# A change to a kernel

A Trainium2 kernel in raw Bass. Each change is traced through the code before it is run; then its result is given, and at the end why.

## The inputs

From the reference program:

~~~python
kernel_name = 'mk_adj_ffn_d1_adj_r2_e482e7'
~~~

The reference program's inputs, by name, type and shape:

~~~text
x: float32 [16, 512, 128]
adj: float32 [512, 512]
L0_gnn_W1: float32 [128, 128]
L0_gnn_b1: float32 [128]
L0_gnn_W2: float32 [128, 128]
L0_gnn_b2: float32 [128]
L0_ffn_W1: float32 [128, 512]
L0_ffn_b1: float32 [512]
L0_ffn_Wg: float32 [512, 8]
L0_ffn_bg: float32 [8]
L0_ffn_Wd: float32 [8, 512, 128]
L0_ffn_bd: float32 [8, 128]
~~~

## The kernel

This version passes the check below. Parts that the changes do not touch are left out, as marked.

~~~python
from contextlib import ExitStack
import concourse.bass as bass
import concourse.mybir as mybir
F32 = mybir.dt.float32
I32 = mybir.dt.int32
ALU = mybir.AluOpType
ACT = mybir.ActivationFunctionType
AX = mybir.AxisListType.X
P = 128
N = 512
NC = N // P
class Order:
    def __init__(self, engine, sem):
        self.engine, self.sem, self.n = engine, sem, 0
    def then(self, instruction):
        instruction.then_inc(self.sem, 1)
        self.n += 1
        self.engine.wait_ge(self.sem, self.n)
    def lag(self, instruction):
        instruction.then_inc(self.sem, 1)
        self.n += 1
        if self.n > 1:
            self.engine.wait_ge(self.sem, self.n - 1)
    def plain(self, instruction):
        instruction.then_inc(self.sem, 1)
        self.n += 1
        return self.n
    def upto(self, number):
        self.engine.wait_ge(self.sem, number)
    def settle(self):
        self.engine.wait_ge(self.sem, self.n)
    def restart(self):
        self.engine.sem_clear(self.sem)
        self.n = 0
class Mem:
    def __init__(self, nc, ctx, prefix=""):
        self.nc, self.ctx, self.prefix = nc, ctx, prefix
    def sb(self, name, shape, dtype=F32):
        return self.ctx.enter_context(self.nc.sbuf_tensor(self.prefix + name, shape, dtype))
    def ps(self, name, shape, dtype=F32):
        return self.ctx.enter_context(self.nc.psum_tensor(self.prefix + name, shape, dtype))
    def sem(self, name):
        return self.ctx.enter_context(self.nc.semaphore(self.prefix + name))
def constants(nc, G):
    with ExitStack() as ctx:
        M = Mem(nc, ctx)
# ... lines 47 to 50 left out
        conv = M.sem("converted")
        block = ctx.enter_context(nc.Block())
        @block.gpsimd
        def _(pool):
            nc.gpsimd.iota(ramp[:], [[1, N]], base=0, channel_multiplier=0).then_inc(iota_done, 1)
            nc.gpsimd.iota(rowi[:], [[P, NC]], base=0, channel_multiplier=1).then_inc(iota_done, 1)
            pool.wait_ge(ident_zero, 1)
            nc.gpsimd.affine_select(out=G.ident[:], in_=G.ident[:], compare_op=ALU.not_equal, fill=1.0,
                                    base=0, pattern=[[-1, P]], channel_multiplier=1).then_inc(ident_done, 1)
            pool.wait_ge(ident_done, 1)
        @block.vector
        def _(dve):
            nc.vector.memset(G.ident[:], 0.0).then_inc(ident_zero, 1)
            nc.vector.memset(G.ones[:], 1.0).then_inc(ones_done, 1)
            nc.vector.memset(G.V[:], 0.0).then_inc(ones_done, 1)
            dve.wait_ge(ones_done, 2)
            dve.wait_ge(iota_done, 2)
            nc.vector.tensor_copy(G.colnum[:], ramp[:]).then_inc(conv, 1)
            nc.vector.tensor_copy(G.rownum[:], rowi[:]).then_inc(conv, 1)
# ... lines 70 to 77 stand in the diff
        A = G.A
        dg = M.sb("dg", [P, NC, P])
        s = M.sb("small", [P, 10, NC])
        cs = M.ps("cs", [P, NC])
        rb = M.ps("rb", [P, N])
        tr = M.ps("tr", [P, NC, N])
        loaded, dchain = M.sem("adj_loaded"), M.sem("dve_order")
# ... lines 85 to 87 left out
        block = ctx.enter_context(nc.Block())
        rs, dd, deg, pos, inv, y, t, y2, dr = (s[:, i, :] for i in range(9))
        @block.sync
        def _(sp):
            sp.dma_start(A[:], adj.rearrange("(c p) n -> p c n", p=P)).then_inc(loaded, 16)
        @block.tensor
        def _(pe):
# ... lines 95 to 109 left out
        def _(act):
            act.wait_ge(dsq, 1)
            nc.scalar.activation(y, inv, ACT.Sqrt).then_inc(rooted, 1)
        @block.vector
        def _(dve):
# ... lines 115 to 139 left out
            dve.sem_inc(diag_ready, 1)
            dve.wait_ge(bcast, 1)
            for c in range(NC):
# ... lines 143 to 145 left out
                o.then(nc.vector.scalar_tensor_tensor(dcc, G.ident[:], dr[:, c:c + 1], dcc, ALU.mult, ALU.add))
            dve.sem_inc(scaled, 1)
            dve.wait_ge(transposed, 1)
            for c in range(NC):
# ... lines 150 to 399 stand in the diff
class Leaf:
    def __init__(self, M):
        f = lambda n, *shape: M.sb("leaf_" + n, [1, *shape])
        self.d, self.e2, self.am, self.nb = f("d", LEAF), f("e2", LEAF), f("am", LEAF), f("nb", LEAF)
# ... lines 404 to 406 left out
        self.w, self.pick, self.pw = f("w", 3, LEAF), f("pick", 3, LEAF), f("pw", LEAF)
        self.s, self.half, self.minus = f("s", 16), f("half", 2), f("minus", 2)
        self.tm, self.track, self.sign = f("tm", 2), f("track", 64, 2), f("sign", 2)
# ... lines 410 to 418 stand in the diff
    order.then(g.memset(Lf.bb[:], TINY))
    order.then(g.memset(Lf.w[:], 0.0))
    order.then(g.memset(Lf.pick[:], 0.0))
    order.then(g.memset(Lf.track[:], 1.0))
    order.then(g.memset(Lf.track[:, :, 1], 0.0))
# ... lines 424 to 430 stand in the diff
    d, e2, w, pick, pw, s = Lf.d, Lf.e2, Lf.w, Lf.pick, Lf.pw, Lf.s
    tt, ts = nc.gpsimd.tensor_tensor, nc.gpsimd.tensor_scalar
    then = order.then
    flag, dlt, h, rt, ab, wi, sg, f1 = (s[:, i:i + 1] for i in range(8))
    half, mone = Lf.half[:, 0:1], Lf.minus[:, 0:1]
# ... lines 436 to 464 left out
    first, mu = Lf.tm[:, 0:1], Lf.tm[:, 1:2]
# ... lines 466 to 470 left out
    am, nb, bb, q, qi, gam, p = Lf.am, Lf.nb, Lf.bb, Lf.q, Lf.qi, Lf.gam, Lf.p
# ... lines 472 to 490 left out
def leaf_finish(nc, G, order):
    Lf = G.leaf
    tt, ts = nc.gpsimd.tensor_tensor, nc.gpsimd.tensor_scalar
    then = order.then
    a, b = Lf.track[:, :, 0], Lf.track[:, :, 1]
    then(ts(b, b, -1.0, Lf.d[:, 0:1], ALU.mult, ALU.add))
    then(tt(a, a, b, ALU.mult))
    then(ts(a, a, 0.0, 2.0, ALU.is_ge, ALU.mult))
    then(ts(a, a, -1.0, None, ALU.add))
    for width in (32, 16, 8, 4, 2, 1):
        then(tt(Lf.track[:, 0:width, 0], Lf.track[:, 0:width, 0], Lf.track[:, width:2 * width, 0], ALU.mult))
    then(ts(Lf.sign[:, 0:1], Lf.s[:, 0:1], -2.0, 1.0, ALU.mult, ALU.add))
    then(tt(Lf.sign[:, 0:1], Lf.sign[:, 0:1], Lf.track[:, 0:1, 0], ALU.mult))
HALF = P // 2
MID = N // 2
POINTS = 15
GROUPS = N // HALF
LANES = GROUPS * POINTS
GRID = HALF * LANES
PASSES = 3
TURN = 32
# ... lines 512 to 514 left out
SUM_ROWS = 4
PAIR_ROWS = 2 * SUM_ROWS
STEPS = 8
def eigenvalues(nc, G):
    with ExitStack() as ctx:
        M = Mem(nc, ctx, "ev_")
        v = nc.vector
        BF = mybir.dt.bfloat16
# ... lines 523 to 525 left out
        sgn = M.sb("sgn", [P, 2, TURN + 1, LANES], BF)
# ... lines 527 to 530 left out
        lo = M.sb("lo", [P, GROUPS])
# ... lines 532 to 536 left out
        sc = M.sb("sc", [P, LANES])
# ... lines 538 to 542 left out
        part = M.sb("part", [P, LANES // 2])
# ... lines 544 to 553 left out
        order_s = M.sem("order")
# ... lines 555 to 562 left out
        block = ctx.enter_context(nc.Block())
        top, bottom = slice(0, HALF), slice(HALF, P)
        flat = lambda a: a.rearrange("p g j -> p (g j)")
# ... lines 566 to 746 left out
        M = Mem(nc, ctx, "vec_")
# ... lines 748 to 761 left out
        part = M.sb("part", [P, N])
# ... lines 763 to 769 left out
        order_s, chain_s = M.sem("order"), M.sem("chain")
        pick_s, max_s, total_s, root_s = M.sem("pick_s"), M.sem("max_s"), M.sem("total_s"), M.sem("root_s")
        block = ctx.enter_context(nc.Block())
# ... lines 773 to 775 left out
        def _(pe):
            pe.wait_ge(pick_s, 1)
            nc.tensor.matmul(lmax[:], G.ones[:], pick[:], start=True, stop=True).then_inc(max_s, 1)
        @block.scalar
        def _(act):
            act.wait_ge(total_s, 1)
            nc.scalar.activation(inv, total, ACT.Sqrt).then_inc(root_s, 1)
# ... lines 783 to 932 left out
        M = Mem(nc, ctx, "bt_")
        v, V, Y = nc.vector, G.V, G.U
# ... lines 935 to 946 left out
        order_s, root_in, rooted = M.sem("order"), M.sem("root_in"), M.sem("rooted")
        y_ready, scaled_s = M.sem("y_ready"), M.sem("scaled")
        pe_s, dve_s = M.sem("pe_done"), M.sem("dve_done")
        block = ctx.enter_context(nc.Block())
        levels = 6
        @block.scalar
        def _(act):
            act.wait_ge(root_in, 1)
            nc.scalar.activation(rt[:], G.tau_b[:], ACT.Sqrt).then_inc(rooted, 1)
# ... lines 956 to 1057 left out
D = 128
# ... lines 1059 to 1061 left out
    mean, var, root, rec, tmp = (st[:, i, 0:rows] for i in range(5))
    wide = lambda a: a.unsqueeze(2).broadcast_to([P, rows, D])
# ... lines 1064 to 1085 left out
def graph_layer(nc, G):
    with ExitStack() as ctx:
        M = Mem(nc, ctx, "gnn_")
# ... lines 1089 to 1096 left out
        py = M.ps("py", [P, 2, N])
        order_s, root_in, rooted = M.sem("order"), M.sem("root_in"), M.sem("rooted")
        f_s, agg_s, a_s, h_s, hr_s, o_s, of_s = (M.sem(n) for n in
            ("f_ready", "agg_ready", "agg_copied", "h_ready", "h_copied", "o_ready", "o_copied"))
        y_s, yf_s = M.sem("y_ready"), M.sem("y_added")
        block = ctx.enter_context(nc.Block())
        GB = N // D
# ... lines 1104 to 1129 left out
        def _(act):
            with act.Fori(0, B) as t:
                act.wait_ge(root_in, t + 1)
                nc.scalar.activation(st[:, 2, :], st[:, 1, :], ACT.Sqrt).then_inc(rooted, 1)
                act.wait_ge(agg_s, t + 1)
                nc.scalar.copy(aT[:], pagg[:]).then_inc(a_s, 1)
                act.wait_ge(h_s, t + 1)
                nc.scalar.activation(hT[:], ph[:], ACT.Relu, bias=G.gb1[:]).then_inc(hr_s, 1)
        @block.vector
        def _(dve):
            dve.wait_ge(G.x_loaded, 16 * NC)
            dve.wait_ge(G.w_loaded, 16 * G.n_loads)
            with dve.Fori(0, B) as t:
                o = Order(dve, order_s)
                o.restart()
                xb = X[:, :, bass.ds(t, 1), :].rearrange("p c b d -> p c (b d)")
# ... lines 1146 to 1153 left out
            for c in range(NC):
                for q in range(B // GB):
                    dve.wait_ge(y_s, i + 1)
                    xs = X[:, c, q * GB:(q + 1) * GB, :].rearrange("p b d -> p (b d)")
# ... lines 1158 to 1161 left out
E = 8
def expert_layer(nc, G, out):
    with ExitStack() as ctx:
        M = Mem(nc, ctx, "ffn_")
# ... lines 1166 to 1174 left out
        sel = M.sb("sel", [P, NC, E])
# ... lines 1176 to 1179 left out
        pT, pH, pB = M.ps("pT", [P, N]), M.ps("pH", [P, 2, N]), M.ps("pB", [P, NC, D])
        pL = pT[:, 0:NC * E].rearrange("p (c e) -> p c e", c=NC)
# ... lines 1182 to 1188 stand in the diff
        @block.tensor
        def _(pe):
            with pe.Fori(0, B) as t:
# ... lines 1192 to 1196 left out
                for j in range(JH):
                    if j > 1:
                        pe.wait_ge(S["h_copied"], t * JH + j - 1)
                    nc.tensor.matmul(pH[:, j % 2, :], G.fW1[:, j * P:(j + 1) * P], xT[:], start=True,
                                     stop=True).then_inc(S["h_ready"], 1)
# ... lines 1202 to 1225 left out
        def _(act):
            with act.Fori(0, B) as t:
                act.wait_ge(root_in, t + 1)
                nc.scalar.activation(st[:, 2, :], st[:, 1, :], ACT.Sqrt).then_inc(rooted, 1)
                act.wait_ge(S["xT_ready"], t + 1)
                nc.scalar.copy(xT[:], pT[:]).then_inc(S["xT_copied"], 1)
                for j in range(JH):
                    act.wait_ge(S["h_ready"], t * JH + j + 1)
                    nc.scalar.activation(hT[:, j, :], pH[:, j % 2, :], ACT.Gelu, bias=G.fb1[:, j:j + 1]).then_inc(S["h_copied"], 1)
                act.wait_ge(S["exp_in"], t + 1)
                nc.scalar.activation(ex[:], lg[:], ACT.Exp).then_inc(S["exp_done"], 1)
                act.wait_ge(S["wT_ready"], t + 1)
# ... lines 1238 to 1244 stand in the diff
                xb = X[:, :, bass.ds(t, 1), :].rearrange("p c b d -> p c (b d)")
                return normalise_stages(nc, o, lambda: dve.wait_ge(rooted, t + 1), lambda: dve.sem_inc(root_in, 1),
                                        xb, f[:], sq[:], st, NC)
            def batch(t, stages):
                top, den, pm, m2 = (mx[:, i, :] for i in range(4))
# ... lines 1250 to 1253 left out
                dve.sem_inc(S["exp_in"], 1)
# ... lines 1255 to 1263 left out
                dve.sem_inc(S["w_ready"], 1)
                xc = lambda c: X[:, c, bass.ds(t, 1), :].rearrange("p b d -> p (b d)")
                for c in range(NC):
# ... lines 1267 to 1271 left out
                    dve.sem_inc(S["y_taken"], 1)
                    if c < len(stages):
                        stages[c]()
                        if c == len(stages) - 1:
                            dve.sem_inc(S["f_ready"], 1)
                dve.wait_ge(S["bias_ready"], t + 1)
                for c in range(NC):
                    o.then(v.tensor_tensor(xc(c), acc[:, c, :], pB[:, c, :], ALU.add))
                dve.sem_inc(S["finished"], 1)
            dve.sem_inc(S["y_taken"], 2)
            for stage in layernorm(0, o):
                stage()
            dve.sem_inc(S["f_ready"], 1)
            with dve.Fori(0, B - 1) as t:
# ... lines 1286 to 1293 stand in the diff
            with sp.Fori(0, B) as t:
                sp.wait_ge(S["finished"], t + 1)
                sp.dma_start(out_v[:, bass.ds(t, 1), :, :].rearrange("p b c d -> p (b c) d"),
                             X[:, :, bass.ds(t, 1), :].rearrange("p c b d -> p c (b d)")).then_inc(S["stored"], 16)
            sp.wait_ge(S["stored"], 16 * B)
def load_everything(nc, G, x, gW1, gb1, gW2, gb2, fW1, fb1, fWg, fbg, fWd, fbd):
    block_ctx = ExitStack()
    with block_ctx as ctx:
        block = ctx.enter_context(nc.Block())
        @block.sync
        def _(sp):
# ... lines 1305 to 1323 left out
def build(nc, x, adj, gW1, gb1, gW2, gb2, fW1, fb1, fWg, fbg, fWd, fbd, out):
    with ExitStack() as ctx:
        M = Mem(nc, ctx)
        G = Globals()
        G.ident = M.sb("ident", [P, P])
        G.ones = M.sb("ones", [P, P])
        G.colnum = M.sb("colnum", [P, N])
        G.rownum = M.sb("rownum", [P, NC])
        G.rowprev = M.sb("rowprev", [P, NC])
        G.rowprev2 = M.sb("rowprev2", [P, NC])
        G.V = M.sb("V", [P, NC, N])
        G.d_b = M.sb("d_b", [P, N])
        G.e_b = M.sb("e_b", [P, N])
# ... lines 1337 to 1345 stand in the diff
        G.fb1, G.fWg, G.fbg, G.fbd = M.sb("fb1", [P, NC]), M.sb("fWg", [P, NC, E]), M.sb("fbg", [P, E]), M.sb("fbd", [E, D])
# ... lines 1347 to 1354 stand in the diff
        load_everything(nc, G, x, gW1, gb1, gW2, gb2, fW1, fb1, fWg, fbg, fWd, fbd)
        back_transform(nc, G)
# ... lines 1357 to 1360 left out
def kernel(**inputs):
# ... lines 1362 to 1367 left out
    for name in _INS:
        a = _np.ascontiguousarray(inputs[name])
        arrays[f"in_{name}"] = a
        args.append(nc.dram_tensor(f"in_{name}", a.shape, _mybir.dt.from_np(a.dtype), kind="ExternalInput").ap())
# ... lines 1372 to 1375 left out
~~~

## The check

Each version is built for the chip and then run in the instruction-level simulator with its race detector on. The run must end, and the outputs must be finite and agree with the reference within bounds. A version can fail by a data race, a semaphore race, a deadlock, NaN or inf, wrong values, a read of memory that it has not written, or a refusal by the build. The simulator fills memory that was never written with NaN and refuses most reads of bytes that still belong to an earlier tile.

## Change 1, to the kernel above

~~~diff
--- before.py
+++ after.py
@@ -70,8 +70,7 @@
             dve.wait_ge(conv, 2)
             nc.vector.tensor_scalar(G.rowprev[:], G.rownum[:], -1.0, None, ALU.add).then_inc(conv, 1)
             nc.vector.tensor_scalar(G.rowprev2[:], G.rownum[:], -2.0, None, ALU.add).then_inc(conv, 1)
-            nc.vector.memset(G.Apad[:, :, N:], 0.0).then_inc(conv, 1)
-            dve.wait_ge(conv, 5)
+            dve.wait_ge(conv, 4)
 def normalised_laplacian(nc, G, adj):
     with ExitStack() as ctx:
         M = Mem(nc, ctx)
@@ -150,250 +149,343 @@
                 o.then(nc.vector.tensor_tensor(A[:, c, :], A[:, c, :], tr[:, c, :], ALU.add))
                 o.then(nc.vector.tensor_scalar(A[:, c, :], A[:, c, :], 0.5, None, ALU.mult))
 NB_PANEL = 8
-FILL_NORM, FILL_COLUMN = 2560, 3072
-def householder(nc, G, b):
-    W = NC - b
-    j0, NB = b * P, N - b * P
-    nb, panels = NB_PANEL, P // NB_PANEL
-    mid = j0 + (W // 2) * P
-    parts = [(j0, mid), (mid, N)] if W > 1 else [(j0, N)]
-    np_ = len(parts)
-    A, ident, ones, rownum, rowprev = G.A, G.ident, G.ones, G.rownum, G.rowprev
+COLUMNS = N - 1
+NUDGE = 1e-11
+FILL_DOTS, FILL_NEXT, FILL_PANEL = 1024, 1024, 1024
+def shape_of(k):
+    return (k + 1) // P, NC - (k + 1) // P, (k + 1) % P
+def parts_of(w0):
+    W = NC - w0
+    mid = (w0 + W // 2) * P
+    return [(w0 * P, mid), (mid, N)] if W > 1 else [(w0 * P, N)]
+def tridiagonalise(nc, G):
+    nb = NB_PANEL
+    A, ident, ones = G.A, G.ident, G.ones
     with ExitStack() as ctx:
-        M = Mem(nc, ctx, f"h{b}_")
-        panel = M.sb("panel", [P, W, 3, nb])
-        panelT = M.sb("panelT", [2 * nb, 2, NB])
-        vpad = M.sb("vpad", [P, W, 32])
-        before = M.sb("before", [P, 1])
-        xs = M.sb("xs", [P, 3, W])
-        signed = M.sb("signed", [P, W])
-        toh = M.sb("toh", [P, W])
-        g = M.sb("g", [P, W])
-        vm = M.sb("vm", [P, W])
-        tp = M.sb("tp", [P, 2, W])
-        onehot = M.sb("onehot", [P, 2, W])
-        below = M.sb("below", [P, 2, W])
-        mv1 = M.sb("mv1", [P, 2, W + 1])
-        mv2 = M.sb("mv2", [P, 3, 2, W])
-        T = M.sb("T", [P, 2, W, 2 * nb])
-        C = M.sb("C", [P, 2, W, 2 * nb])
-        cd = M.sb("cd", [P, 2, 2 * nb])
-        cor = M.sb("cor", [P, 2, W])
+        M = Mem(nc, ctx, "h_")
+        VW = M.sb("VW", [P, NC, 2, 2 * nb])
+        panelT = M.sb("panelT", [2 * nb, 2, N])
+        vp = M.sb("vp", [P, NC, 32])
+        junk = M.sb("junk", [P, 2, NC])
+        mvn = M.sb("mvn", [P, 2])
+        mvd = M.sb("mvd", [P, 3])
+        below = M.sb("below", [P, P, NC])
+        pivot = M.sb("pivot", [P, P, NC])
+        xtm = M.sb("xtm", [P, NC])
+        rym = M.sb("rym", [P, NC])
+        y = M.sb("y", [P, NC])
+        a_col = M.sb("a_col", [P, NC])
+        m1 = M.sb("m1", [P, NC])
+        m2 = M.sb("m2", [P, NC])
+        C = M.sb("C", [P, 2, NC, 2 * nb])
+        cor = M.sb("cor", [P, 2, NC])
         rows = M.sb("rows", [P, N])
-        sel = M.sb("sel", [P, 1])
+        zr = M.sb("zr", [P, 2 * nb])
+        sel = M.sb("sel", [P, NC])
+        guard = M.sb("guard", [P, 1])
         zeros = M.sb("zeros", [P, N], mybir.dt.bfloat16)
-        sa = M.sb("sa", [P, 2])
-        pd = M.sb("pd", [P, 3])
         sc = M.sb("sc", [P, 12])
-        upd = M.ps("upd", [P, W, N])
-        trp = M.ps("trp", [P, 2, N])
+        sg, root, rcp, tw, den, r, op, c0, c1, c2, z1, hh = (sc[:, i:i + 1] for i in range(12))
+        z2 = M.sb("z2", [P, 1])
+        trailing = M.ps("trailing", [P, NC - 1, N])
         prow = M.ps("prow", [P, 2, N])
-        psd, ps2 = trp[:, 0, 0:4 * W * nb], trp[:, 0, 4 * W * nb:4 * W * nb + 6 * W]
-        pcol, ps1 = trp[:, 1, 0:W], trp[:, 1, W:W + 2 * (W + 1)]
-        names = ("dve_order", "setup", "mv1_ready", "sums_ready", "norm_in", "norm_ready", "v_ready", "products_ready",
-                 "rows_ready", "rows_copied", "panel_sums_ready", "pcol_ready", "mv2_ready", "dots_ready",
-                 "panel_full", "transposed", "transposes_copied", "updates_ready", "A_updated",
-                 "stored")
-        names += (("leaf_order",) if LEAF_SWEEPS[b] else ())
+        dve_bank, norm_bank, z_bank = M.ps("dve_bank", [P, N]), M.ps("norm_bank", [P, N]), M.ps("z_bank", [P, N])
+        pcol, pd = dve_bank[:, 0:NC], dve_bank[:, NC:NC + 2]
+        nrm = norm_bank[:, 0:2]
+        zz, pdw = z_bank[:, 0:4 * nb].rearrange("p (a j) -> p a j", a=2), z_bank[:, 4 * nb:4 * nb + 3]
+        upd = lambda i: trailing[:, i - 1, :] if i else prow[:, 1, :]
+        spare = trailing[:, NC - 2, :]
+        names = ("dve_order", "act_order", "setup", "first_entry", "first_sum", "first_stored", "x_ready", "norm_in",
+                 "norm_ready", "root_ready", "scalars_ready", "v_ready", "rows_ready", "rows_copied", "zrow_ready",
+                 "zrow_copied", "z_ready", "pcol_ready", "dots_in", "dots_ready", "w_dots_ready", "dots_taken", "h_ready", "w_ready",
+                 "transposed", "transposes_copied", "updates_ready", "A_updated", "leaf_order")
         S = {n: M.sem(n) for n in names}
-        root, rcp, twice, sgn, sig, den, tau, htau, v1, k1, h = (sc[:, i:i + 1] for i in range(11))
         block = ctx.enter_context(nc.Block())
+        panels = [k for k in range(COLUMNS) if k % nb == nb - 1 and k + 1 < COLUMNS]
+        ended = lambda k: k // nb
+        parts_before = [0]
+        for k in range(COLUMNS):
+            parts_before.append(parts_before[-1] + (2 if shape_of(k)[1] > 2 else 0))
+        z_before = [0]
+        zrow_before = [0]
+        for k in range(COLUMNS):
+            z_before.append(z_before[-1] + (1 if k % nb else 0))
+            zrow_before.append(zrow_before[-1] + (1 if k % nb and shape_of(k)[1] > 2 else 0))
+        adds_before = {}
+        adds = 0
+        for k in panels:
+            adds_before[k] = adds
+            adds += len(parts_of(shape_of(k + 1)[0]))
         def keep_clock(columns):
             while columns > 0:
                 n = min(columns, N)
-                nc.tensor.matmul(upd[:, 0, 0:n], zeros[:, 0:P], zeros[:, 0:n], start=True, stop=True)
+                nc.tensor.matmul(spare[:, 0:n], zeros[:, 0:P], zeros[:, 0:n], start=True, stop=True)
                 columns -= n
         @block.tensor
         def _(pe):
+            mm = nc.tensor.matmul
+            def end_of_panel(k):
+                w1 = shape_of(k + 1)[0]
+                pe.wait_ge(S["w_ready"], k + 1)
+                for half in range(2):
+                    for i in range(w1, NC):
+                        last = nc.tensor.transpose(prow[0:2 * nb, half, i * P:(i + 1) * P],
+                                                   VW[:, i, half, :], ident[:])
+                    last.then_inc(S["transposed"], 1)
+                keep_clock(FILL_PANEL)
+                pe.wait_ge(S["transposes_copied"], 2 * (ended(k) + 1))
+                for i in range(w1, NC):
+                    last = mm(upd(i)[:, w1 * P:N], panelT[:, 0, i * P:(i + 1) * P], panelT[:, 1, w1 * P:N],
+                              start=True, stop=True)
+                    last.then_inc(S["updates_ready"], 1)
+            pe.wait_ge(S["first_entry"], 1)
+            mm(pdw[:, 0:1], ones[:], mvd[:, 0:1], start=True, stop=True).then_inc(S["first_sum"], 1)
             pe.wait_ge(S["setup"], 1)
-            with pe.Fori(0, panels) as q:
-                for t in range(nb):
-                    s = q * nb + t
-                    pe.wait_ge(S["mv1_ready"], s + 1)
-                    nc.tensor.matmul(ps1, ones[:], mv1[:].rearrange("p a c -> p (a c)"),
-                                     start=True, stop=True).then_inc(S["sums_ready"], 1)
-                    keep_clock(FILL_NORM)
-                    pe.wait_ge(S["v_ready"], s + 1)
+            for k in range(COLUMNS):
+                w0, W, p = shape_of(k)
+                n = 2 * (k % nb)
+                parts = parts_of(w0)
+                VWn, WVn = VW[:, :, 0, 0:n], VW[:, :, 1, 0:n]
+                def norm():
+                    pe.wait_ge(S["norm_in"], k + 1)
+                    mm(nrm, ones[:], mvn[:], start=True, stop=True).then_inc(S["norm_ready"], 1)
+                def pivot_row():
+                    return mm(zz[:, 1, 0:n], ident[:, p:p + 1].broadcast_to([P, P]), WVn[:, w0, :],
+                              start=True, stop=True)
+                def updated(part):
+                    if n == 0 and k:
+                        pe.wait_ge(S["A_updated"], adds_before[k - 1] + part + 1)
+                pe.wait_ge(S["x_ready"], k + 1)
+                if n == 0:
+                    norm()
+                    if k:
+                        end_of_panel(k - 1)
+                if W > 2:
                     for part, (lo, hi) in enumerate(parts):
+                        updated(part)
                         for i in range(W):
-                            last = nc.tensor.matmul(prow[32 * i:32 * i + 32, part, lo:hi], vpad[:, i, :],
-                                                    A[:, b + i, lo:hi], start=True, stop=True)
+                            last = mm(prow[32 * i:32 * i + 32, part, lo:hi], vp[:, w0 + i, :], A[:, w0 + i, lo:hi],
+                                      start=True, stop=True)
                         last.then_inc(S["rows_ready"], 1)
-                        if part == 0:
-                            pe.wait_ge(S["products_ready"], s + 1)
-                            nc.tensor.matmul(psd, ones[:], T[:].rearrange("p g w j -> p (g w j)"),
-                                             start=True, stop=True).then_inc(S["panel_sums_ready"], 1)
+                        if n and part == 0:
+                            norm()
+                    if n:
+                        pe.wait_ge(S["rows_copied"], parts_before[k] + 1)
+                        pe.wait_ge(S["w_ready"], k)
+                        for i in range(W):
+                            last = mm(prow[32 * i:32 * i + 32, 0, 0:n], vp[:, w0 + i, :], WVn[:, w0 + i, :],
+                                      start=True, stop=True)
+                        last.then_inc(S["zrow_ready"], 1)
+                        pe.wait_ge(S["dots_taken"], k)
+                        pivot_row()
                     for part, (lo, hi) in enumerate(parts):
-                        pe.wait_ge(S["rows_copied"], np_ * s + part + 1)
+                        pe.wait_ge(S["rows_copied"], parts_before[k] + part + 1)
+                        if n and part:
+                            pe.wait_ge(S["zrow_copied"], zrow_before[k] + 1)
+                            mm(zz[:, 0, 0:n], sel[:, W - 1:W].broadcast_to([P, P]), zr[:, 0:n],
+                               start=True, stop=True).then_inc(S["z_ready"], 1)
                         for c in range(lo // P, hi // P):
-                            last = nc.tensor.matmul(pcol[:, c - b:c - b + 1], rows[:, c * P:(c + 1) * P], sel[:],
-                                                    start=True, stop=True)
+                            last = mm(pcol[:, c:c + 1], rows[:, c * P:(c + 1) * P], sel[:, W - 1:W],
+                                      start=True, stop=True)
                     last.then_inc(S["pcol_ready"], 1)
-                    pe.wait_ge(S["mv2_ready"], s + 1)
-                    nc.tensor.matmul(ps2, ones[:], mv2[:].rearrange("p a g c -> p (a g c)"),
-                                     start=True, stop=True).then_inc(S["dots_ready"], 1)
-                    keep_clock(FILL_COLUMN)
-                pe.wait_ge(S["panel_full"], q + 1)
-                for half in range(2):
-                    for i in range(W):
-                        last = nc.tensor.transpose(trp[0:2 * nb, half, i * P:(i + 1) * P],
-                                                   panel[:, i, half:half + 2, :].rearrange("p a j -> p (a j)"),
-                                                   ident[:])
-                    last.then_inc(S["transposed"], 1)
-                pe.wait_ge(S["transposes_copied"], 2 * q + 2)
-                for i in range(W):
-                    nc.tensor.matmul(upd[:, i, 0:NB], panelT[:, 0, i * P:(i + 1) * P], panelT[:, 1, :],
-                                     start=True, stop=True).then_inc(S["updates_ready"], 1)
-                pe.wait_ge(S["A_updated"], q + 1)
+                else:
+                    for part in range(W):
+                        updated(part)
+                        for i in range(W):
+                            last = mm(pcol[:, w0 + part:w0 + part + 1], A[:, w0 + i, (w0 + part) * P:(w0 + part + 1) * P],
+                                      vp[:, w0 + i, 0:1], start=(i == 0), stop=(i == W - 1))
+                        if n and part == 0:
+                            norm()
+                    last.then_inc(S["pcol_ready"], 1)
+                    if n:
+                        pe.wait_ge(S["w_ready"], k)
+                        pe.wait_ge(S["dots_taken"], k)
+                        pivot_row()
+                        for i in range(W):
+                            last = mm(zz[:, 0, 0:n], vp[:, w0 + i, 0:1].broadcast_to([P, P]), WVn[:, w0 + i, :],
+                                      start=(i == 0), stop=(i == W - 1))
+                        last.then_inc(S["z_ready"], 1)
+                keep_clock(FILL_DOTS)
+                pe.wait_ge(S["dots_in"], k + 1)
+                mm(pd, ones[:], mvd[:, 0:2], start=True, stop=True).then_inc(S["dots_ready"], 1)
+                if k:
+                    pe.wait_ge(S["dots_taken"], k)
+                mm(pdw, ones[:], mvd[:], start=True, stop=True).then_inc(S["w_dots_ready"], 1)
+                keep_clock(FILL_NEXT)
         @block.scalar
         def _(act):
-            with act.Fori(0, panels) as q:
-                for t in range(nb):
-                    s = q * nb + t
-                    k = s + j0
-                    act.wait_ge(S["norm_in"], s + 1)
-                    nc.scalar.activation(root, sa[:, 0:1], ACT.Sqrt).then_inc(S["norm_ready"], 1)
-                    act.wait_ge(S["v_ready"], s + 1)
-                    nc.scalar.copy(G.V[:, b:NC, bass.ds(k, 1)].rearrange("p c o -> p (c o)"), vpad[:, :, 0])
-                    for part, (lo, hi) in enumerate(parts):
-                        act.wait_ge(S["rows_ready"], np_ * s + part + 1)
-                        nc.scalar.copy(rows[0:32 * W, lo:hi], prow[0:32 * W, part, lo:hi]).then_inc(S["rows_copied"], 1)
-                    act.wait_ge(S["mv2_ready"], s + 1)
-                    nc.scalar.copy(G.e_b[:, bass.ds(k, 1)], sig).then_inc(S["stored"], 1)
-                    nc.scalar.copy(G.tau_b[:, bass.ds(k, 1)], tau).then_inc(S["stored"], 1)
-                    act.wait_ge(S["mv1_ready"], s + 2)
-                    nc.scalar.copy(G.d_b[:, bass.ds(k, 1)], pd[:, 2:3]).then_inc(S["stored"], 1)
-                for half in range(2):
-                    act.wait_ge(S["transposed"], 2 * q + half + 1)
-                    nc.scalar.copy(panelT[:, half, :], trp[0:2 * nb, half, 0:NB]).then_inc(S["transposes_copied"], 1)
-        if LEAF_SWEEPS[b]:
-            @block.gpsimd
-            def _(pool):
-                if b == 1:
-                    leaf_start(nc, G, pool, Order(pool, S["leaf_order"]))
-                done = sum(LEAF_SWEEPS[:b])
-                with pool.Fori(0, LEAF_SWEEPS[b]) as t:
-                    o = Order(pool, S["leaf_order"])
+            o = Order(act, S["act_order"])
+            copy, line = nc.scalar.copy, nc.scalar.activation
+            def scalars_of_w(k):
+                act.wait_ge(S["w_dots_ready"], k + 1)
+                o.then(line(z1, pdw[:, 2:3], ACT.Identity, scale=c2))
+                o.then(line(z2[:], pdw[:, 1:2], ACT.Identity, scale=c1, bias=z1))
+                line(hh, pdw[:, 0:1], ACT.Identity, scale=c0, bias=z2[:]).then_inc(S["h_ready"], 1)
+                copy(G.t1_b[:, k:k + 1], pdw[:, 0:1]).then_inc(S["dots_taken"], 1)
+            act.wait_ge(S["first_sum"], 1)
+            copy(G.d_b[:, 0:1], pdw[:, 0:1]).then_inc(S["first_stored"], 1)
+            for k in range(COLUMNS):
+                w0, W, p = shape_of(k)
+                n = 2 * (k % nb)
+                if n == 0:
+                    o.settle()
                     o.restart()
-                    leaf_sweep(nc, G, o, t + done)
-                if done + LEAF_SWEEPS[b] == SWEEPS:
-                    leaf_finish(nc, G, o)
+                if k:
+                    scalars_of_w(k - 1)
+                def square_root():
+                    act.wait_ge(S["norm_ready"], k + 1)
+                    line(root, nrm[:, 0:1], ACT.Sqrt, bias=guard[:]).then_inc(S["root_ready"], 1)
+                if n == 0:
+                    square_root()
+                    if k:
+                        act.wait_ge(S["transposed"], 2 * ended(k - 1) + 1)
+                        w1 = shape_of(k)[0]
+                        copy(panelT[:, 0, w1 * P:N], prow[0:2 * nb, 0, w1 * P:N]).then_inc(S["transposes_copied"], 1)
+                if W > 2:
+                    for part, (lo, hi) in enumerate(parts_of(w0)):
+                        act.wait_ge(S["rows_ready"], parts_before[k] + part + 1)
+                        copy(rows[0:32 * W, lo:hi], prow[0:32 * W, part, lo:hi]).then_inc(S["rows_copied"], 1)
+                        if n and part == 0:
+                            square_root()
+                    if n:
+                        act.wait_ge(S["zrow_ready"], zrow_before[k] + 1)
+                        copy(zr[0:32 * W, 0:n], prow[0:32 * W, 0, 0:n]).then_inc(S["zrow_copied"], 1)
+                elif n:
+                    square_root()
+                act.wait_ge(S["scalars_ready"], k + 1)
+                o.plain(line(c0, G.tau_b[:, k:k + 1], ACT.Identity, scale=0.5))
+                o.then(line(c1, G.tau_b[:, k:k + 1], ACT.Identity, scale=G.s_b[:, k:k + 1]))
+                o.plain(line(c2, c1, ACT.Identity, scale=G.s_b[:, k:k + 1]))
+                act.wait_ge(S["v_ready"], k + 1)
+                o.then(copy(G.V[:, w0:NC, k], VW[:, w0:NC, 0, n]))
+            scalars_of_w(COLUMNS - 1)
+        @block.gpsimd
+        def _(pool):
+            pool.wait_ge(S["first_stored"], 1)
+            pool.wait_ge(S["dots_taken"], LEAF)
+            leaf_start(nc, G, pool, Order(pool, S["leaf_order"]))
+            with pool.Fori(0, SWEEPS) as t:
+                o = Order(pool, S["leaf_order"])
+                o.restart()
+                leaf_sweep(nc, G, o, t)
+            leaf_finish(nc, G, o)
         @block.vector
         def _(dve):
             dv = nc.vector
             o = Order(dve, S["dve_order"])
-            o.plain(dv.memset(rows[:], 0.0))
-            o.plain(dv.memset(zeros[:], 0.0))
-            o.plain(dv.memset(vpad[:], 0.0))
-            o.plain(dv.memset(panel[:], 0.0))
-            o.then(dv.memset(mv1[:], 0.0))
-            o.plain(dv.memset(mv1[:, 0, W:W + 1], 1e-24))
-            o.then(dv.memset(mv2[:], 0.0))
-            o.then(dv.memset(sel[:], 0.0))
-            for i in range(W):
-                o.then(dv.memset(sel[32 * i:32 * i + 1, :], 1.0))
-            rn, rp, rp2 = rownum[:, b:NC], rowprev[:, b:NC], G.rowprev2[:, b:NC]
-            x, xb = G.xcol[:, 0, b:NC], G.xcol[:, 1, b:NC]
-            def norm_inputs(kn):
-                dv.tensor_tensor(mv1[:, 0, 0:W], xb, xb, ALU.mult)
-                dv.scalar_tensor_tensor(mv1[:, 1, 0:W], rp2, kn, xb, ALU.is_equal,
-                                        ALU.mult).then_inc(S["mv1_ready"], 1)
-            if b == 0:
-                o.then(dv.tensor_copy(x, A[:, :, 0]))
-                o.then(dv.scalar_tensor_tensor(xb, rn, 0.0, x, ALU.is_gt, ALU.mult))
-            now = G.colnum[:, j0:j0 + 1]
-            o.plain(dv.tensor_scalar(below[:, 0, :], rn, now, None, ALU.is_gt))
-            o.plain(dv.tensor_scalar(below[:, 1, :], rp, now, None, ALU.is_gt))
-            o.plain(dv.tensor_scalar(onehot[:, 1, :], rn, now, None, ALU.is_equal))
-            o.then(dv.tensor_scalar(before[:], G.colnum[:, j0:j0 + 1], -1.0, None, ALU.add))
+            tt, ts, stt = dv.tensor_tensor, dv.tensor_scalar, dv.scalar_tensor_tensor
+            o.plain(tt(mvd[:, 0:1], A[:, 0, 0:1], ident[:, 0:1], ALU.mult))
+            o.settle()
+            dve.sem_inc(S["first_entry"], 1)
+            for tile in (rows, zeros, vp, VW, sel, zr, pivot):
+                o.plain(dv.memset(tile[:], 0.0))
+            o.plain(dv.memset(below[:], 1.0))
+            o.plain(dv.memset(guard[:], 1e-37))
+            o.settle()
+            for w in range(NC):
+                o.plain(dv.memset(sel[32 * w:32 * w + 1, w:NC], 1.0))
+            o.plain(dv.tensor_copy(pivot[:, :, 0], ident[:]))
+            o.then(ts(below[:, :, 0], G.colnum[:, 0:P], G.rownum[:, 0:1], None, ALU.is_lt))
+            dve.wait_ge(S["first_sum"], 1)
+            o.then(tt(vp[:, :, 0], A[:, :, 0], below[:, 0, :], ALU.mult))
+            stt(vp[:, :, 0], pivot[:, 0, :], NUDGE, vp[:, :, 0], ALU.mult, ALU.add).then_inc(S["x_ready"], 1)
+            dve.wait_ge(S["x_ready"], 1)
             dve.sem_inc(S["setup"], 1)
-            norm_inputs(before[:])
-            o = Order(dve, S["dve_order"])
-            v = vpad[:, :, 0]
-            VW = panel[:, :, 0:2, :].rearrange("p w a j -> p w (a j)")
-            WV = panel[:, :, 1:3, :].rearrange("p w a j -> p w (a j)")
-            wide, two_wide = [P, W, 2 * nb], [P, 2, W, 2 * nb]
-            with dve.Fori(0, panels) as q:
-                o.restart()
-                for t in range(nb):
-                    s = q * nb + t
-                    k = s + j0
-                    kn = G.colnum[:, bass.ds(k, 1)]
-                    now = t % 2
-                    if t:
-                        o.upto(mask_step)
-                    oh, B0, B1 = onehot[:, now, :], below[:, now, :], below[:, 1 - now, :]
-                    o.plain(dv.tensor_tensor(oh, B0, B1, ALU.subtract))
-                    dve.wait_ge(S["sums_ready"], s + 1)
-                    dv.reduce_sum(sa[:], ps1.rearrange("p (a c) -> p a c", a=2), AX).then_inc(S["norm_in"], 1)
-                    dv.tensor_tensor(mv2[:, 2, 0, :], onehot[:, 1 - now, :], x, ALU.mult)
-                    dve.wait_ge(S["norm_in"], s + 1)
-                    o.then(dv.tensor_scalar(sgn, sa[:, 1:2], 0.0, 0.5, ALU.is_ge, ALU.subtract))
-                    o.plain(dv.tensor_scalar(signed[:], oh, sgn, None, ALU.mult))
-                    dve.wait_ge(S["norm_ready"], s + 1)
-                    o.then(dv.reciprocal(rcp, root))
-                    o.then(dv.scalar_tensor_tensor(twice, rcp, sa[:, 0:1], root, ALU.mult, ALU.add))
-                    dv.scalar_tensor_tensor(v, signed[:], twice, xb, ALU.mult, ALU.add).then_inc(S["v_ready"], 1)
-                    o.plain(dv.tensor_tensor(sig, sgn, twice, ALU.mult))
-                    dv.tensor_tensor(T[:, 1, :, :], WV, oh.unsqueeze(2).broadcast_to(wide), ALU.mult)
-                    dve.wait_ge(S["v_ready"], s + 1)
-                    dv.tensor_tensor(T[:, 0, :, :], WV, v.unsqueeze(2).broadcast_to(wide),
-                                     ALU.mult).then_inc(S["products_ready"], 1)
+            def w_column(k):
+                w0, W, p = shape_of(k)
+                t = k % nb
+                dve.wait_ge(S["h_ready"], k + 1)
+                o.then(stt(m2[:, w0:NC], VW[:, w0:NC, 0, 2 * t], hh, m1[:, w0:NC], ALU.mult, ALU.subtract))
+                flat = VW[:].rearrange("p w a j -> p w (a j)")
+                first = 2 * t + 1
+                ts(flat[:, w0:NC, first:first + 2 * nb:2 * nb - 1], m2[:, w0:NC].unsqueeze(2).broadcast_to([P, W, 2]),
+                   G.tau_b[:, k:k + 1], None, ALU.mult).then_inc(S["w_ready"], 1)
+            def update(k):
+                w1 = shape_of(k + 1)[0]
+                dve.wait_ge(S["transposed"], 2 * ended(k) + 2)
+                dv.tensor_copy(panelT[:, 1, w1 * P:N], prow[0:2 * nb, 1, w1 * P:N]).then_inc(S["transposes_copied"], 1)
+                for part, (lo, hi) in enumerate(parts_of(w1)):
+                    for i in range(w1, NC):
+                        if part == 0:
+                            dve.wait_ge(S["updates_ready"], updates_before[k] + i - w1 + 1)
+                        last = tt(A[:, i, lo:hi], A[:, i, lo:hi], upd(i)[:, lo:hi], ALU.add)
+                        if i < NC - 1:
+                            o.plain(last)
+                    last.then_inc(S["A_updated"], 1)
+            updates_before, done = {}, 0
+            for k in panels:
+                updates_before[k] = done
+                done += shape_of(k + 1)[1]
+            for k in range(COLUMNS):
+                w0, W, p = shape_of(k)
+                t = k % nb
+                n = 2 * t
+                blocks = slice(w0, NC)
+                x = vp[:, blocks, 0]
+                s, tau = G.s_b[:, k:k + 1], G.tau_b[:, k:k + 1]
+                first = ident[:, p:p + 1]
+                if n == 0:
                     o.settle()
-                    o.then(dv.scalar_tensor_tensor(den, sa[:, 1:2], sig, sa[:, 0:1], ALU.mult, ALU.add))
-                    o.plain(dv.reciprocal(tau, den))
-                    dv.tensor_copy(panel[:, :, 0:3:2, t],
-                                   v.unsqueeze(2).broadcast_to([P, W, 2]))
-                    o.then(dv.tensor_tensor(v1, sa[:, 1:2], sig, ALU.add))
-                    dv.tensor_scalar(toh[:], oh, tau, None, ALU.mult)
-                    o.then(dv.tensor_scalar(k1, v1, tau, tau, ALU.mult, ALU.mult))
-                    dv.scalar_tensor_tensor(g[:], v, k1, toh[:], ALU.mult, ALU.subtract)
-                    dv.tensor_tensor(vm[:], v, B1, ALU.mult)
-                    o.plain(dv.tensor_scalar(htau, tau, 0.5, None, ALU.mult))
-                    dve.wait_ge(S["panel_sums_ready"], s + 1)
-                    o.then(dv.reduce_sum(cd[:], psd.rearrange("p (g w j) -> p g j w", g=2, w=W), AX))
-                    o.then(dv.tensor_tensor(C[:], VW.unsqueeze(1).broadcast_to(two_wide),
-                                            cd[:].unsqueeze(2).broadcast_to(two_wide), ALU.mult))
-                    o.then(dv.reduce_sum(cor[:], C[:], AX))
-                    dv.tensor_tensor(mv2[:, 0, 1, :], cor[:, 0, :], g[:], ALU.mult)
-                    dv.tensor_tensor(mv2[:, 1, 1, :], cor[:, 0, :], v, ALU.mult)
-                    o.plain(dv.tensor_tensor(xs[:, 0, :], cor[:, 1, :],
-                                             G.Apad[:, b:NC, bass.ds(k + 1, 1)].rearrange("p c o -> p (c o)"),
-                                             ALU.add))
-                    dve.wait_ge(S["pcol_ready"], s + 1)
-                    dv.tensor_tensor(mv2[:, 0, 0, :], pcol, g[:], ALU.mult)
-                    dv.tensor_tensor(mv2[:, 1, 0, :], pcol, v, ALU.mult).then_inc(S["mv2_ready"], 1)
-                    o.then(dv.tensor_tensor(tp[:, 0, :], pcol, cor[:, 0, :], ALU.add))
-                    o.then(dv.scalar_tensor_tensor(tp[:, 1, :], tp[:, 0, :], tau, B0,
-                                                   ALU.mult, ALU.mult))
-                    o.then(dv.scalar_tensor_tensor(xs[:, 1, :], tp[:, 1, :], v1, xs[:, 0, :],
-                                                   ALU.mult, ALU.subtract))
-                    o.plain(dv.tensor_tensor(xs[:, 2, :], xs[:, 1, :], B1, ALU.mult))
-                    dve.wait_ge(S["dots_ready"], s + 1)
-                    o.then(dv.reduce_sum(pd[:], ps2.rearrange("p (a c) -> p a c", a=3), AX))
-                    o.plain(dv.scalar_tensor_tensor(xb, vm[:], pd[:, 0:1], xs[:, 2, :], ALU.mult, ALU.subtract))
-                    o.lag(dv.scalar_tensor_tensor(x, v, pd[:, 0:1], xs[:, 1, :], ALU.mult, ALU.subtract))
-                    norm_inputs(kn)
-                    h_step = o.plain(dv.tensor_scalar(h, pd[:, 1:2], tau, htau, ALU.mult, ALU.mult))
-                    mask_step = o.plain(dv.tensor_scalar(B0, rp2, kn, None, ALU.is_gt))
-                    o.upto(h_step)
-                    o.plain(dv.scalar_tensor_tensor(panel[:, :, 1, t],
-                                                    v, h, tp[:, 1, :], ALU.mult, ALU.subtract))
-                o.settle()
-                dve.sem_inc(S["panel_full"], 1)
-                dve.wait_ge(S["transposed"], 2 * q + 2)
-                dv.memset(panel[:], 0.0)
-                for i in range(W):
-                    dve.wait_ge(S["updates_ready"], W * q + i + 1)
-                    a = A[:, b + i, j0:N]
-                    last = dv.tensor_tensor(a, a, upd[:, i, 0:NB], ALU.add)
-                last.then_inc(S["A_updated"], 1)
-                dve.wait_ge(S["A_updated"], q + 1)
-            dve.wait_ge(S["stored"], 3 * P)
-            o.then(dv.tensor_scalar(G.e_b[:, j0:j0 + P], G.e_b[:, j0:j0 + P], -1.0, None, ALU.mult))
+                    o.restart()
+                o.plain(stt(junk[:, 0, blocks], x, 1.0, x, ALU.mult, ALU.mult, accum_out=mvn[:, 0:1]))
+                o.then(tt(mvn[:, 1:2], vp[:, w0, 0:1], first, ALU.mult))
+                dve.sem_inc(S["norm_in"], 1)
+                if k:
+                    w_column(k - 1)
+                dve.wait_ge(S["root_ready"], k + 1)
+                o.then(dv.reciprocal(rcp, root))
+                o.plain(ts(sg, nrm[:, 1:2], 0.0, 0.5, ALU.is_ge, ALU.subtract))
+                o.then(stt(tw, rcp, nrm[:, 0:1], root, ALU.mult, ALU.add))
+                o.then(tt(s, sg, tw, ALU.mult))
+                o.plain(ts(den, s, nrm[:, 1:2], s, ALU.add, ALU.mult))
+                o.then(dv.reciprocal(r, s))
+                o.then(dv.reciprocal(tau, den))
+                dve.sem_inc(S["scalars_ready"], 1)
+                if n == 0 and k:
+                    update(k - 1)
+                flat = VW[:].rearrange("p w a j -> p w (a j)")
+                pair = [P, W, 2]
+                if n == 0 and k:
+                    dve.wait_ge(S["transposed"], 2 * ended(k - 1) + 2)
+                stt(flat[:, blocks, n:n + 2 * nb + 2:2 * nb + 1], pivot[:, p, 0:W].unsqueeze(2).broadcast_to(pair), s,
+                    x.unsqueeze(2).broadcast_to(pair), ALU.mult, ALU.add).then_inc(S["v_ready"], 1)
+                o.plain(stt(xtm[:, blocks], x, tau, below[:, p, 0:W], ALU.mult, ALU.mult))
+                if n:
+                    dve.wait_ge(S["z_ready"], z_before[k] + 1)
+                    wide = [P, 2, W, n]
+                    o.then(tt(C[:, :, blocks, 0:n], VW[:, blocks, 0, 0:n].unsqueeze(1).broadcast_to(wide),
+                              zz[:, :, 0:n].unsqueeze(2).broadcast_to(wide), ALU.mult))
+                    o.then(dv.reduce_sum(cor[:, :, blocks], C[:, :, blocks, 0:n], AX))
+                    o.plain(tt(a_col[:, blocks], cor[:, 1, blocks], A[:, blocks, k + 1], ALU.add))
+                    dve.wait_ge(S["pcol_ready"], k + 1)
+                    o.then(tt(y[:, blocks], pcol[:, blocks], cor[:, 0, blocks], ALU.add))
+                else:
+                    o.plain(dv.tensor_copy(a_col[:, blocks], A[:, blocks, k + 1]))
+                    dve.wait_ge(S["pcol_ready"], k + 1)
+                    o.then(dv.tensor_copy(y[:, blocks], pcol[:, blocks]))
+                o.plain(stt(junk[:, 1, blocks], x, 1.0, y[:, blocks], ALU.mult, ALU.mult, accum_out=mvd[:, 0:1]))
+                o.plain(ts(mvd[:, 2:3], a_col[:, w0:w0 + 1], first, 0.5, ALU.mult, ALU.mult))
+                o.then(tt(mvd[:, 1:2], y[:, w0:w0 + 1], first, ALU.mult))
+                dve.sem_inc(S["dots_in"], 1)
+                o.then(stt(rym[:, blocks], y[:, blocks], r, below[:, p, 0:W], ALU.mult, ALU.mult))
+                if k + 1 < COLUMNS:
+                    w1, _, p1 = shape_of(k + 1)
+                    nudged = rym[:, w1:w1 + 1]
+                    o.plain(stt(nudged, ident[:, p1:p1 + 1], -NUDGE, nudged, ALU.mult, ALU.add))
+                o.then(stt(m1[:, blocks], a_col[:, blocks], s, y[:, blocks], ALU.mult, ALU.add))
+                dve.wait_ge(S["dots_ready"], k + 1)
+                o.then(ts(op, pd[:, 0:1], r, pd[:, 1:2], ALU.mult, ALU.add))
+                stt(x, xtm[:, blocks], op, rym[:, blocks], ALU.mult, ALU.subtract).then_inc(S["x_ready"], 1)
+                dve.wait_ge(S["x_ready"], k + 2)
+            o.restart()
+            dve.wait_ge(S["first_stored"], 1)
+            dve.wait_ge(S["dots_taken"], COLUMNS)
+            o.plain(ts(G.e_b[:, 0:COLUMNS], G.s_b[:, 0:COLUMNS], -1.0, None, ALU.mult))
+            o.then(dv.reciprocal(rows[:, 0:COLUMNS], G.s_b[:, 0:COLUMNS]))
+            o.then(tt(G.d_b[:, 1:N], G.t1_b[:, 0:COLUMNS], rows[:, 0:COLUMNS], ALU.mult))
+            o.then(tt(G.d_b[:, 1:N], G.d_b[:, 1:N], rows[:, 0:COLUMNS], ALU.mult))
 LEAF = 16
 CUTS = (16, 32, 64, 128, 256)
-LEAF_SWEEPS = (0, 18, 18, 0, 0)
 SWEEPS = 36
 EPS = 2.0 ** -24
 TINY = 1e-30
@@ -410,9 +502,12 @@
 def leaf_start(nc, G, pool, order):
     Lf = G.leaf
     g = nc.gpsimd
-    order.then(g.tensor_copy(Lf.d[:], G.d_b[0:1, 0:LEAF]))
-    order.then(g.memset(Lf.e2[:], 0.0))
-    order.then(g.tensor_tensor(Lf.e2[:, 0:LEAF - 1], G.e_b[0:1, 0:LEAF - 1], G.e_b[0:1, 0:LEAF - 1], ALU.mult))
+    order.then(g.tensor_copy(Lf.d[:, 0:1], G.d_b[0:1, 0:1]))
+    order.then(g.tensor_tensor(Lf.e2[:], G.s_b[0:1, 0:LEAF], G.s_b[0:1, 0:LEAF], ALU.mult))
+    order.then(g.memset(Lf.nb[:], -1.0))
+    order.then(g.tensor_tensor(Lf.am[:], Lf.e2[:], Lf.nb[:], ALU.pow))
+    order.then(g.tensor_tensor(Lf.d[:, 1:LEAF], G.t1_b[0:1, 0:LEAF - 1], Lf.am[:, 0:LEAF - 1], ALU.mult))
+    order.then(g.memset(Lf.e2[:, LEAF - 1:LEAF], 0.0))
     order.then(g.memset(Lf.s[:], 0.0))
     order.then(g.memset(Lf.half[:], 0.5))
     order.then(g.memset(Lf.minus[:], -1.0))
@@ -424,7 +519,7 @@
     for i in range(LEAF):
         order.then(g.memset(Lf.pw[:, i:i + 1], float(2 ** i)))
     a, last = Lf.x[:, 0:1], slice(LEAF - 1, LEAF)
-    order.then(g.tensor_scalar(a, G.e_b[0:1, last], -1.0, G.e_b[0:1, last], ALU.mult, ALU.max))
+    order.then(g.tensor_scalar(a, G.s_b[0:1, last], -1.0, G.s_b[0:1, last], ALU.mult, ALU.max))
     order.then(g.tensor_tensor(Lf.d[:, last], Lf.d[:, last], a, ALU.subtract))
 def leaf_sweep(nc, G, order, number):
     Lf = G.leaf
@@ -1182,7 +1277,8 @@
         pE = M.ps("pE", [P, 2, 2, N])
         order_s, root_in, rooted = M.sem("order"), M.sem("root_in"), M.sem("rooted")
         names = ("f_ready", "xT_ready", "xT_copied", "h_ready", "h_copied", "logits_ready", "exp_in", "exp_done",
-                 "w_ready", "wT_ready", "wT_copied", "bias_ready", "y_ready", "y_taken", "stored", "finished")
+                 "w_ready", "wT_ready", "wT_copied", "bias_ready", "y_ready", "y_taken", "stored", "finished",
+                 "setup", "last_batch")
         S = {n: M.sem(n) for n in names}
         block = ctx.enter_context(nc.Block())
         out_v = out.rearrange("b (c p) d -> p b c d", p=P)
@@ -1238,7 +1334,7 @@
                 nc.scalar.copy(wT[:], pT[0:E, :]).then_inc(S["wT_copied"], 1)
         @block.vector
         def _(dve):
-            o = Order(dve, order_s)
+            o = Order(dve, S["setup"])
             o.then(v.tensor_scalar(rank[:], G.colnum[:, 0:E], -1.0, float(E), ALU.mult, ALU.add))
             wide = lambda a: a.unsqueeze(2).broadcast_to([P, NC, E])
             def layernorm(t, o):
@@ -1286,8 +1382,7 @@
                 o = Order(dve, order_s)
                 o.restart()
                 batch(t, layernorm(t + 1, o))
-            o = Order(dve, order_s)
-            o.restart()
+            o = Order(dve, S["last_batch"])
             batch(B - 1, ())
         @block.sync
         def _(sp):
@@ -1337,9 +1432,8 @@
         G.tau_b = M.sb("tau_b", [P, N])
         G.lam = M.sb("lam", [P, NC])
         G.leaf = Leaf(M)
-        G.Apad = M.sb("A", [P, NC, N + 1])
-        G.A = G.Apad[:, :, 0:N]
-        G.xcol = M.sb("xcol", [P, 2, NC])
+        G.A = M.sb("A", [P, NC, N])
+        G.s_b, G.t1_b = M.sb("s_b", [P, N]), M.sb("t1_b", [P, N])
         G.YT = M.sb("YT", [P, NC, N])
         G.x_loaded, G.w_loaded, G.n_loads = M.sem("x_loaded"), M.sem("w_loaded"), 9 + E
         G.gW1, G.gW2, G.gb1, G.gb2 = M.sb("gW1", [P, D]), M.sb("gW2", [P, D]), M.sb("gb1", [P, 1]), M.sb("gb2", [P, D])
@@ -1347,8 +1441,7 @@
         G.U, G.UT = G.A, G.YT
         constants(nc, G)
         normalised_laplacian(nc, G, adj)
-        for b in range(NC):
-            householder(nc, G, b)
+        tridiagonalise(nc, G)
         eigenvalues(nc, G)
         eigenvectors(nc, G)
         G.X, G.fW1, G.fWd = M.sb("X", [P, NC, B, D]), M.sb("fW1", [P, HID]), M.sb("fWd", [P, NC, E * D])
~~~

### Trace

1. Hunks in order.
- constants: the `Apad` memset goes and the wait becomes `conv` 4.
- tridiagonalisation: four `householder` blocks become one unrolled `tridiagonalise` over `COLUMNS = N - 1`, with new tiles, 8 PSUM banks and 29 semaphores.
- `leaf_start`: builds d and e2 from `G.s_b` and `G.t1_b`.
- `expert_layer`: semaphores `setup` and `last_batch` replace reuse of `order_s`.
- `build`: `G.A` becomes a plain [P, 4, 512] tile, `xcol` goes, and `s_b` and `t1_b` appear.

2. constants. `conv` gets 2 increments from the copies and 2 from rowprev and rowprev2, so 4 is right. The memset was the fifth. Column N of `Apad` has no reader left, because the last A column read is `k + 1` = 511.

3. PSUM space. `trailing` takes 3 banks, `prow` 2, and `dve_bank`, `norm_bank`, `z_bank` 3, for a total of 8. It fits.

4. Does `spare` (trailing bank 2, also `upd(3)`) get filler zeros while DVE still needs it? At k=8 PE runs `end_of_panel(7)`: filler first, then the update matmuls. The next filler follows `updated(0)` and `updated(1)`, that is `A_updated` 1 and 2, each raised by the last add (i=3) of its part. With W=1 there is one part and one wait. The filler cannot touch live data.

5. `upd(0)` is `prow[:, 1, :]`, which also holds the second transpose. PE waits `transposes_copied` 2*(0+1)=2, one from ACT and one from DVE. Row products into bank 1 wait for `updated(1)`. Both uses are closed.

6. z_bank. At column k, `pivot_row` waits `dots_taken` k, raised by ACT's last read of `pdw` for k-1. DVE reads `zz` after `z_ready`, then raises `dots_in`, and only then does PE rewrite `pdw`. At k=0, ACT's first `pdw` copy precedes its root on ACT's FIFO queue, and root_ready leads to `dots_in` 1. In norm_bank, DVE reads only after `root_ready`, so ACT and DVE do not overlap there.

7. Can columns deadlock? For k=1: DVE raises `norm_in` 2, then waits `h_ready` 1, which ACT gives after `w_dots_ready` 1. PE does rows part 0, norm, rows part 1, then waits `w_ready` 1 for the z row. ACT copies part 0, takes the root, and copies part 1 and zr. DVE then gets `root_ready` 2, `z_ready` 1 and `pcol_ready` 2. At k=8, `end_of_panel(7)` waits `w_ready` 8, given by `w_column(7)` ahead of `update(7)`. At k=510, W=1, the z branch uses `z_before[510]`. No cycle appears.

8. Strided writes. v goes to flat n and n+17: half 0 column n, half 1 column n+1. w goes to 2t+1 and 2t+16: half 0 column 2t+1, half 1 column 2t. At t=7 the v slice ends at 32, within the 32 elements. The transposed product is v·wT + w·vT, as the additive update needs.

9. Algebra. With v = x + s·e, `den` = (s+x_p)·s and tau = 1/den. The next column is tau·x·(r·x·y + y_p) - y·r below the pivot, matching `xtm`, `op` and `rym`. `hh` = 0.5·tau·xy + tau·s·y_p + tau·s²·(0.5·a_pp) is right. d[k+1] = t1/s² matches the end and the leaf. The nudge keeps s near 1e-11 or above, so tau stays finite.

10. Block change: k=127 has w0=1, p=0 and is the last of its panel. `end_of_panel(127)` starts from block 1, where every v and w column of the panel was written.

11. Same-engine order on A. `update(k-1)` adds into A, then come the v instruction and `xtm`, then `tensor_copy(a_col[:, blocks], A[:, blocks, k + 1])`. At k=8 no wait between them covers the adds; `pcol_ready` is waited only afterwards. The Trainium skill's VectorE page says a same-engine read-after-write needs a semaphore, yet measured one intervening DVE operation as removing the stale read. Here two intervene. A race report is possible, though not certain from these lines.

12. Order counters. DVE and ACT settle before each panel restart. Before the final `o.restart()` on DVE, the `o.then` on `op` waited for every earlier increment. In `leaf_start`, pool waits `first_stored` and `dots_taken` 16, covering d[0], t1[0:15] and s[0:16]. `LEAF_SWEEPS` summed to 36, and the single loop uses `SWEEPS` = 36.

13. expert_layer. `rank` and the first layer norm count on `setup`, the loop restarts `order_s`, and the last batch counts on `last_batch`. No clear is shared.

14. Who writes the last column of the persistent vectors? The old code ran 4·128 = 512 columns, and its ACT copy `G.tau_b[:, bass.ds(k, 1)]` reached k=511. The new loop is `for k in range(COLUMNS)`, k=0..510, and `tau` is `G.tau_b[:, k:k + 1]`. The last tau write is column 510. `G.e_b` is written in `0:COLUMNS`, likewise leaving column 511.

15. Is `tau_b[:, 511]` initialised elsewhere? The new memsets in `tridiagonalise` are rows, zeros, vp, VW, sel, zr, pivot, below, guard and sel rows. constants' vector block fills ident, ones, V, colnum, rownum, rowprev and rowprev2. `G.tau_b = M.sb("tau_b", [P, N])` only allocates. The left-out eigen stages are unseen.

16. Is it read? back_transform runs `nc.scalar.activation(rt[:], G.tau_b[:], ACT.Sqrt)` over all 512 columns. Unless a left-out line writes it, element 511 on every partition is unwritten and holds the NaN fill. The zero column 511 of V would not mask it, since NaN times zero stays NaN.

17. Ranking. Unless a left-out line writes it, `tau_b[:, 511]` is read unwritten by the full-width square root on every schedule. The A read in step 11 comes earlier but depends on how same-engine distance is judged. NaN in the output would be a consequence of the first. The expected failure is a read of memory never written, at the latest in back_transform, or earlier if a left-out stage reads `e_b[:, 511]`.

Verdict before the run: it reads memory that it has not written, or goes out of bounds (chance of passing: 10 in 100).

### Result

The version failed with a data race.

~~~text
RaceCondition: Single-core race (core 0)
READ(A) without proper synchronization with prior op WRITE(A) which is DVE instruction #278, but this READ is only synchronized with DVE instructions through #277.
Prior Instruction I-24871 : DVE TensorTensor wait:S[h_updates_ready]>=1 out=[dt.float32@A_set:[[2048, 128], [1, 256]]] in=[dt.float32@A_set:[[2048, 128], [1, 256]], dt.float32@h_prow_set+512:[[1024, 128], [1, 256]]] op=AluOpType.add  update:S[h_dve_order]++1
Current Instruction I-24885 : DVE TensorCopy out=[dt.float32@h_a_col_set:[[4, 128], [1, 4]]] in=[dt.float32@A_set+9:[[2048, 128], [512, 4]]]  update:S[h_dve_order]++1
~~~

## Trying a fix

Step 11 found it: write DVE #278, I-24871, waits `h_updates_ready` 1; read I-24885 fetches `A_set+9`, column 9 at k=8, synchronised only through #277. `a_col` must wait for `A_updated`, raised by the last add. Steps 14 to 16 add column 511, which no printed line writes, filled here too.

~~~diff
--- before.py
+++ after.py
@@ -382,4 +382,6 @@
             o.plain(dv.memset(below[:], 1.0))
             o.plain(dv.memset(guard[:], 1e-37))
+            o.plain(dv.memset(G.tau_b[:, COLUMNS:N], 1.0))
+            o.plain(dv.memset(G.e_b[:, COLUMNS:N], -NUDGE))
             o.settle()
             for w in range(NC):
@@ -461,4 +463,6 @@
                     o.then(tt(y[:, blocks], pcol[:, blocks], cor[:, 0, blocks], ALU.add))
                 else:
+                    if k:
+                        dve.wait_ge(S["A_updated"], adds_before[k - 1] + len(parts_of(w0)))
                     o.plain(dv.tensor_copy(a_col[:, blocks], A[:, blocks, k + 1]))
                     dve.wait_ge(S["pcol_ready"], k + 1)
~~~

At k=8 the wait asks for 0 + 2 increments, both raised by adds already issued, so it cannot deadlock, and it covers every add of the panel at each later start. The two fills close any NaN path through column 511: V's column 511 is zero, so a finite tau there has no effect, and the off-diagonal is negligible. Left-out readers of `e_b` and faults not yet reached remain the risk. Chance of passing: 77 in 100.

The patched version passed the check.

The run confirms that the wait on `A_updated`, 2 at k=8, cures the race in the simulator; the patched version was not run on a chip. It holds the copy, and what DVE issues after it, until the adds are done, and gives up no part of the change. The reported write raises `h_dve_order`, not `A_updated`; the wait covers it because the adds that raise `A_updated` come later in DVE's in-order queue. The two fills of column 511 were not tested alone. That they are needed, that "a finite tau there has no effect" and that "the off-diagonal is negligible" are guesses at left-out lines.

## Why change 1 failed

The check's race detector wants DVE to wait on its own earlier writes before it reads them, and the Trainium skill's VectorE page likewise says that a same-engine read-after-write needs a semaphore. The first kernel had `dve.wait_ge(S["A_updated"], q + 1)` after its adds. In the rewrite only PE waits on `A_updated`, and DVE reaches `pcol_ready` after the copy.

Harm on a chip is unclear and not run. The page measured that one intervening DVE op removed the stale read, and at least two intervene here, but it gives that as a measurement, not a guarantee.

The trace in hindsight. Step 11 found the exact pair, then closed on "A race report is possible, though not certain". It let a measurement of stale data on silicon weaken the ordering rule, although the check includes a race detector. The removed wait on `A_updated`, beside adds whose semaphores DVE does not wait on before the copy, was enough to predict the report. Its count of two intervening ops is also wrong for k=8: column 9 lies in part 0, so four part 1 adds, the v instruction and `xtm` make six after the last add that matters. Two holds only where the column lies in the last part.

Steps 15 to 17 ranked an unwritten `tau_b[:, 511]` first. The failing version stopped at the race, and the patched version fills the column. Step 15 admitted unseen stages, yet the verdict treated them as writing nothing there.

Step 2's count of 4 for `conv` is right, and the arithmetic of steps 8 and 9 holds.

To carry over. When a rewrite removes a wait between DVE writes and a later DVE read of the same tile, check that a wait or an explicit drain of DVE before the read covers those writes; a wait can be on their own increments, on the increment of a later DVE compute instruction (not of a `sem_inc`), or on an answer from another engine that waited for them. A wait by PE on that semaphore does not help a DVE read issued before DVE waits for PE's answer.
